# A change to a kernel

A Trainium2 kernel in raw Bass. Each change is traced through the code before it is run; then its result is given, and at the end why.

## The inputs

The reference program's inputs, by name, type and shape:

~~~text
x: float32 [1250, 512]
src: int32 [40000]
dst: int32 [40000]
edge_attr_20: float32 [40000, 20]
edge_attr_3: float32 [40000, 3]
edge_weight: float32 [40000]
L0_gnn_W1: float32 [512, 512]
L0_gnn_b1: float32 [512]
L0_gnn_W2: float32 [512, 512]
L0_gnn_b2: float32 [512]
L1_gnn_W_self1: float32 [512, 512]
L1_gnn_W_neigh1: float32 [512, 512]
L1_gnn_b1: float32 [512]
L1_gnn_W_self2: float32 [512, 512]
L1_gnn_W_neigh2: float32 [512, 512]
L1_gnn_b2: float32 [512]
L2_gnn_W: float32 [512, 512]
L2_gnn_bias: float32 [512]
L3_gnn_W_in2f_s: float32 [128, 128]
L3_gnn_W_in2f_v: float32 [128, 128]
L3_gnn_Wf1: float32 [20, 128]
L3_gnn_bf1: float32 [128]
L3_gnn_Wf2: float32 [128, 768]
L3_gnn_bf2: float32 [768]
L3_gnn_W1_s: float32 [256, 128]
L3_gnn_W1_v: float32 [256, 128]
L3_gnn_W2_s: float32 [128, 128]
L3_gnn_W2_v: float32 [128, 128]
~~~

## The kernel

This version passes the check below. Parts that the changes do not touch are left out, as marked.

~~~python
import math
from contextlib import ExitStack
import numpy as np
import concourse.bass as bass
from concourse import mybir
P = 128
N, D, E = 1250, 512, 40000
NT = (N + P - 1) // P
TAIL = N - (NT - 1) * P
KT = D // P
PIECES = [(0, 512), (512, 512), (1024, N - 1024)]
EP, EJ = 125, 320
LJ = 32
PAIR, SRC = 0, 1
BUCKETS = [NT * NT, NT]
AB = 4
PAIR_CHUNKS = 2 * AB * math.ceil((E + NT * NT * (P - 1)) // P / (2 * AB))
GROUP = 4
USED = (E + NT * (P - 1)) // P
FOURS = math.ceil((USED - 3 * NT) / 4)
LISTS = [(4, FOURS, 0), (2, NT, 80), (1, NT, 96)]
assert FOURS <= 80 and FOURS * 4 + NT * 3 >= USED and NT % 2 == 0
EMPTY = USED
SRC_CHUNKS = 8 * math.ceil((EMPTY + GROUP) / 8)
CHUNKS = [PAIR_CHUNKS, SRC_CHUNKS]
GROUPS = FOURS + NT // 2 + math.ceil(NT / GROUP)
def items_of(g):
    if g < FOURS:
        return [(g, 0, 4)]
    if g < FOURS + NT // 2:
        return [(LISTS[1][2] + 2 * (g - FOURS) + k, 2 * k, 2) for k in range(2)]
    one = GROUP * (g - FOURS - NT // 2)
    return [(LISTS[2][2] + one + k, k, 1) for k in range(min(GROUP, NT - one))]
def items_before(g):
    return sum(len(items_of(k)) for k in range(g)) if isinstance(g, int) else g
def chunks_of(g):
    return sum(n for _, _, n in items_of(g)) if isinstance(g, int) else GROUP
def loads_in(i, s):
    return sum(len(items_of(2 * k + s)) for k in range(i + 1)) if isinstance(i, int) else i + 1
LOOP_TO = (FOURS - 2) // 2
assert 2 * (LOOP_TO - 1) + 3 < FOURS
BLOCKS_J = EJ // LJ
PERM_BLOCKS = [1, 4, 6, 8]
DMA_BLOCKS = [t for t in range(BLOCKS_J) if t not in PERM_BLOCKS]
DMA_COLS = [t * LJ + c for t in DMA_BLOCKS for c in range(LJ)]
PERM_COLS = [j for j in range(EJ) if j // LJ not in DMA_BLOCKS]
PARTS_W = 3
FIELDS = 2 + PARTS_W
RING = 4
HALF_B = 5
STEP = 4
PERM_LAG = 3
PERM_FROM = 2 * LJ // STEP + PERM_LAG
LATE = EJ // STEP - PERM_FROM + 2 * PERM_LAG
LAST = 16
PAIR_COLS, SRC_COLS = 4, 32
STAGED = 4
BURST = 8
FILL = SRC_CHUNKS // 8
assert SRC_CHUNKS % FILL == 0
C_ONE, C_Y, C_R, C_SRC, C_DST = 20, 21, 24, 25, 26
ATT = 21
SIDE = C_DST - ATT
PRODUCTS = 6
AW_COLS = (NT - 1) * N + NT * P
MSG = 8 * P
Y0 = float(1.0 / np.sqrt(4.0 * np.pi))
Y1_SCALE = float(np.sqrt(3.0 / (4.0 * np.pi)))
EPS = 1e-5
STAGES = [("l0_xT", NT), ("l0_up", NT), ("l0_agg", 12), ("l0_down", NT),
# ... lines 71 to 73 left out
NB = 8
def build(nc, x, src, dst, edge_attr_20, edge_attr_3, edge_weight,
# ... lines 76 to 78 left out
    ALU, ACT, AX = mybir.AluOpType, mybir.ActivationFunctionType, mybir.AxisListType
    ds = bass.ds
    pair_table = nc.dram_tensor("pair_table", [P * PAIR_CHUNKS, PAIR_COLS], f32, kind="Internal").ap()
    src_table = nc.dram_tensor("src_table", [P * SRC_CHUNKS, SRC_COLS], f32, kind="Internal").ap()
    records = nc.dram_tensor("records", [EP, EJ * SRC_COLS], f32, kind="Internal").ap()
    z_table = nc.dram_tensor("z_table", [N, D], f32, kind="Internal").ap()
    ctx = ExitStack()
    with ctx:
        def sb(name, shape, dt=f32):
            return ctx.enter_context(nc.sbuf_tensor(name, shape, dt))
        def sem(name):
            return ctx.enter_context(nc.semaphore(name))
        adj_t = sb("adj_t", [P, 2 * AW_COLS])
        adj = adj_t[:, :].rearrange("p (k n) -> p k n", k=2)
        with nc.sbuf_tensor("dense", [P, NT * D + 2 * KT * N], f32) as dense:
            pass
        dense_r = sb("dense_r", [P, NT * D + 2 * KT * N], f32r)
        xb = dense[:, 0:NT * D].rearrange("p (t n) -> p t n", t=NT)
        T1 = dense[:, NT * D:NT * D + KT * N].rearrange("p (k n) -> p k n", k=KT)
        T2 = dense[:, NT * D + KT * N:NT * D + 2 * KT * N].rearrange("p (k n) -> p k n", k=KT)
        xa_t = sb("xa", [P, NT * D])
# ... lines 100 to 102 left out
        PAIR_AT = 7168
# ... lines 104 to 128 left out
        def carve(parts, n, dt=f32):
            words = n if dt != bf16 else (n + 1) // 2
            v = adj_t[0:parts, at[0]:at[0] + words]
            at[0] += words
            return v if dt == f32 else v.bitcast(dt)
# ... lines 134 to 157 left out
        CLEAR_FROM, CLEAR_TO = 6500, EJ * BUCKETS[PAIR] // 2
# ... lines 159 to 171 left out
        assert KT * N <= 5000
        xT0 = adj_t[:, 0:KT * N].rearrange("p (k n) -> p k n", k=KT)
        at[0] = 0
        agg = carve(P, NT * MSG)
        zg = carve(P, 2 * GROUP * D).rearrange("p (s c n) -> p s c n", s=2, c=GROUP)
        recg = carve(P, 2 * GROUP * SRC_COLS).rearrange("p (s c w) -> p s c w", s=2, c=GROUP)
        side = carve(P, 2 * GROUP * SIDE).rearrange("p (s c w) -> p s c w", s=2, c=GROUP)
        dsti = carve(P, 2 * GROUP, i32).rearrange("p (s c) -> p s c", s=2)
        msg = carve(P, GROUP * (MSG + P)).rearrange("p (c n) -> p c n", c=GROUP)
        h32 = carve(P, D)
        att = carve(P, 2 * GROUP * PRODUCTS * ATT, bf16).rearrange("p (s c k w) -> p s c k w", s=2, c=GROUP, k=PRODUCTS)
        att_rest = carve(P, GROUP * ATT).rearrange("p (c w) -> p c w", c=GROUP)
        fT = carve(PRODUCTS * ATT, 2 * D, bf16).rearrange("p (s n) -> p s n", s=2)
        identb = carve(P, P, bf16)
        sp = carve(P, D)
        vy = carve(P, GROUP * P).rearrange("p (c n) -> p c n", c=GROUP)
        oh = carve(P, GROUP * P).rearrange("p (c n) -> p c n", c=GROUP)
        aT = carve(P, 2 * MSG).rearrange("p (s m n) -> p s m n", s=2, m=8)
        wf2_hi, wf2_lo = [dense_r[:, NT * D + 2 * N + k * D:NT * D + 2 * N + (k + 1) * D] for k in range(2)]
        h_hi, h_lo = [dense_r[:, NT * D + KT * N + 2 * k * D:NT * D + KT * N + 2 * (k + 1) * D].rearrange("p (s n) -> p s n", s=2) for k in range(2)]
        ones_r = dense_r[:, NT * D + 3 * N:NT * D + 3 * N + P]
        bf2_r = dense_r[:, NT * D + 3 * N + P:NT * D + 3 * N + P + D]
        svT = T1[:, 1, 0:2 * P].rearrange("p (s n) -> p s n", s=2)
        w1vT = aT[:, 0, 0:2, :]
        assert at[0] <= 2 * AW_COLS
        wl = wring[:, :, :, :].rearrange("p a b c -> p (a b c)")
        wl_at = [0]
        def wcarve(parts, n, dt=f32):
            words = n if dt != bf16 else n // 2
            v = wl[0:parts, wl_at[0]:wl_at[0] + words]
            wl_at[0] += words
            return v if dt == f32 else v.bitcast(dt)
        in_w = wcarve(P, 2 * P).rearrange("p (k n) -> p k n", k=2)
        w1s = wcarve(P, 2 * P).rearrange("p (k n) -> p k n", k=2)
        w1v = wcarve(P, 2 * P).rearrange("p (k n) -> p k n", k=2)
        w2sv = wcarve(P, 2 * P).rearrange("p (k n) -> p k n", k=2)
        wf1_f = wcarve(PRODUCTS * ATT, P)
        wf1_h = wcarve(PRODUCTS * ATT, P, bf16)
        wf1_sb = wcarve(PRODUCTS * ATT, P, bf16)
        part_w = wcarve(PRODUCTS * ATT, 4)
        wf2_sb = wcarve(P, D)
        bf2_f = wcarve(P, D)
        bf2_t = wcarve(P, D)
        bf2_lo = wcarve(P, D)
        half_t = wcarve(P, 1)
        stat = ybuf[:, 0:2 * NT].rearrange("p (k t) -> p k t", k=2)
        wf2_raw = T1[:, 0, 0:D]
        ps = [ctx.enter_context(nc.psum_tensor(f"ps{i}", [P, 512], f32)) for i in range(6)]
        ps67 = ctx.enter_context(nc.psum_tensor("ps67", [P, 1024], f32))
# ... lines 221 to 252 left out
        sq_ready, norm_ready = sem("sq_ready"), sem("norm_ready")
        var_ready, std_ready = sem("var_ready"), sem("std_ready")
        pair_rec_ready = sem("pair_rec_ready")
        ones_ready = sem("ones_ready")
# ... lines 257 to 260 left out
        loops_out = sem("loops_out")
        sel_ready = sem("sel_ready")
        selw_ready = sem("selw_ready")
        blk_done, blk_added = sem("blk_done"), sem("blk_added")
        full = sem("full")
        done = {name: sem("done_" + name) for name, _ in STAGES}
        w_in = [sem(f"w_in{k}") for k in range(2)]
        bias_in, b1_in = sem("bias_in"), sem("b1_in")
        z_out = sem("z_out")
        l3w_in, l3w_ready = sem("l3w_in"), sem("l3w_ready")
        in_w_ready = sem("in_w_ready")
        rec_in = [sem(f"rec_in{k}") for k in range(2)]
        z_in = [[sem(f"z_in{s}{c}") for c in range(GROUP)] for s in range(2)]
        dsti_ready, att_step, side_ready = sem("dsti_ready"), sem("att_step"), sem("side_ready")
        fT_done, fT_ready, u_done, sp_ready, h_ready = sem("fT_done"), sem("fT_ready"), sem("u_done"), sem("sp_ready"), sem("h_ready")
        hi_ready, lo_ready = sem("hi_ready"), sem("lo_ready")
        sp_chain = sem("sp_chain")
        vy_first, vy_chain = sem("vy_first"), sem("vy_chain")
        oh_ready = sem("oh_ready")
        filt_done, msg_a, msg_ready, cmul_ready = sem("filt_done"), sem("msg_a"), sem("msg_ready"), sem("cmul_ready")
        scat_chunk = sem("scat_chunk")
        agg_added = sem("agg_added")
        agg_zero = sem("agg_zero")
        t_done, aT_ready, sv_done, svT_ready, o_done, o_read = sem("t_done"), sem("aT_ready"), sem("sv_done"), sem("svT_ready"), sem("o_done"), sem("o_read")
        act_sv, v_done = sem("act_sv"), sem("v_done")
        wT_done, wT_copied, w12_done, w12_ready = sem("wT_done"), sem("wT_copied"), sem("w12_done"), sem("w12_ready")
        y_ready, out_done = sem("y_ready"), sem("out_done")
        def wait_alone(eng, s, value):
            eng.wait_ge(s, value).then_inc(tick, 1)
        class Chain:
            def __init__(self, eng, s):
                self.eng, self.s, self.n = eng, s, 0
            def __call__(self, ins):
                self.n += 1
                ins.then_inc(self.s, 1)
                self.eng.wait_ge(self.s, self.n)
        first = {}
        total = 0
        for name, count in STAGES:
            first[name] = total
            total += count
        place = [(name, k) for name, count in STAGES for k in range(count)]
        def rows_of(t):
            return P if t < NT - 1 else TAIL
        PAIR_SCATTERED = 16 * len(DMA_COLS) // 2
        SRC_SCATTERED = 16 * EJ // 2
        AB_IT = PAIR_CHUNKS // (2 * AB)
        L3_LOADS = 8 + 2 * PRODUCTS
        block = ctx.enter_context(nc.Block())
        @block.sync
        def _(sp_eng):
# ... lines 312 to 365 left out
            def load_group(i, s):
                g = 2 * i + s
                if not isinstance(i, int) or i > 0:
                    wait_alone(sp_eng, att_step, 4 * (g - 1))
                    wait_alone(sp_eng, side_ready, g - 1)
                    wait_alone(sp_eng, dsti_ready, g - 1)
                for slot, c, n in items_of(g) if isinstance(g, int) else [(g, 0, GROUP)]:
                    at = sp_eng.value_load(src_at[0:1, ds(slot, 1)], min_val=0, max_val=EMPTY * SRC_COLS)
                    sp_eng.dma_start(recg[:, s, c:c + n, :].rearrange("p c w -> p (c w)"),
                                     tsrc[:, ds(at, n * SRC_COLS)]).then_inc(rec_in[s], 16)
# ... lines 376 to 386 left out
            for t in range(NT):
                sp_eng.wait_ge(y_ready, t + 1)
                sp_eng.dma_start(out[t * P:t * P + rows_of(t), :], xa[0:rows_of(t), t, :]).then_inc(out_done, 16)
            sp_eng.wait_ge(out_done, 16 * NT)
        @block.gpsimd
        def _(pool):
            g = nc.gpsimd
            link = Chain(pool, gchain)
            link(g.memset(window[:, :], 0.0))
            link(g.memset(window[:, LJ - 1:LJ], 1.0))
# ... lines 397 to 418 left out
            g.memset(rec0[:, :, C_ONE:C_ONE + 1], 1.0).then_inc(recs_ready, 1)
            pool.wait_ge(pair_rec_ready, 2)
            pool.wait_ge(filled, 16 * (2 + SRC_CHUNKS // FILL))
            for q, j in enumerate(DMA_COLS):
                m, k = q // (2 * BURST), (q // BURST) % 2
                if j % LJ == 0:
                    pool.wait_ge(rows_ready[PAIR], DMA_BLOCKS.index(j // LJ) + 1)
                if q % BURST == 0 and m > 0:
                    pool.wait_ge(pair_scat[k], 16 * BURST * m)
                g.indirect_dma_start(out=pair_table, out_offset=bass.IndirectOffsetOnAxis(ap=rows_i[PAIR][0:EP, j:j + 1].bitcast(u32), axis=0),
                                     in_=pair_rec[:, j, :], in_offset=None).then_inc(pair_scat[k], 16)
            def stage(i, k):
                j = i * (2 * STAGED) + k * STAGED
                pool.dma_start(st_rec[0:EP, k, :], records[:, ds(j * SRC_COLS, STAGED * SRC_COLS)]).then_inc(st_load[k], 16)
                g.tensor_copy(st_idx[0:EP, k, :], rows_i[SRC][0:EP, ds(j, STAGED)]).then_inc(staged, 1)
            def scatter(i, k):
                wait_alone(pool, staged, 2 * i + k + 1)
                wait_alone(pool, st_load[k], 16 * (i + 1))
                for c in range(STAGED):
                    g.indirect_dma_start(out=src_table, out_offset=bass.IndirectOffsetOnAxis(ap=st_idx[0:EP, k, c:c + 1].bitcast(u32), axis=0),
                                         in_=st_rec[0:EP, k, c * SRC_COLS:(c + 1) * SRC_COLS], in_offset=None).then_inc(src_scat[k], 16)
            def turn(i):
                for k in range(2):
                    if not isinstance(i, int) or i > 0:
                        wait_alone(pool, src_scat[k], 16 * STAGED * i)
                    stage(i, k)
                    scatter(i, k)
            pool.wait_ge(rows_ready[SRC], BLOCKS_J)
            pool.wait_ge(rec_out, 16)
            turn(0)
            with pool.Fori(1, EJ // (2 * STAGED)) as i:
                turn(i)
            def split(i, s):
                gi = 2 * i + s
                wait_alone(pool, rec_in[s], 16 * loads_in(i, s))
                if not (isinstance(gi, int) and gi < 2):
                    wait_alone(pool, fT_done, gi - 1)
                x, parts = recg[:, s, :, 0:ATT], att[:, s, :, :, :]
                g.tensor_copy(parts[:, :, 0:3, :], x.unsqueeze(2).to_broadcast([P, GROUP, 3, ATT])).then_inc(att_step, 1)
                wait_alone(pool, att_step, 4 * gi + 1)
                g.tensor_tensor(att_rest, x, parts[:, :, 0, :], ALU.subtract).then_inc(att_step, 1)
                wait_alone(pool, att_step, 4 * gi + 2)
                g.tensor_copy(parts[:, :, 3:5, :], att_rest.unsqueeze(2).to_broadcast([P, GROUP, 2, ATT])).then_inc(att_step, 1)
                wait_alone(pool, att_step, 4 * gi + 3)
                g.tensor_tensor(parts[:, :, 5, :], att_rest, parts[:, :, 3, :], ALU.subtract).then_inc(att_step, 1)
            def gather(i, s, c):
                gi = 2 * i + s
                n = GROUP * gi + c
                if c == 0:
                    wait_alone(pool, rec_in[s], 16 * loads_in(i, s))
                    if not (isinstance(gi, int) and gi < 2):
                        wait_alone(pool, msg_ready, GROUP * (gi - 1))
                        wait_alone(pool, cmul_ready, GROUP * (gi - 1))
                    g.tensor_copy(side[:, s, :, :], recg[:, s, :, ATT:ATT + SIDE]).then_inc(side_ready, 1)
                    g.tensor_copy(dsti[:, s, :], recg[:, s, :, C_DST]).then_inc(dsti_ready, 1)
                    wait_alone(pool, dsti_ready, gi + 1)
                    if isinstance(gi, int) and gi == 0:
                        pool.wait_ge(z_out, 16 * NT)
                if not (isinstance(n, int) and n < 2 * GROUP):
                    wait_alone(pool, msg_ready, n - 2 * GROUP + 1)
                g.indirect_dma_start(out=zg[:, s, c, :], out_offset=None, in_=z_table,
                                     in_offset=bass.IndirectOffsetOnAxis(ap=dsti[:, s, c:c + 1].bitcast(u32), axis=0)).then_inc(z_in[s][c], 16)
            def hidden_lo(i, s):
                gi = 2 * i + s
                wait_alone(pool, hi_ready, gi + 1)
                if not (isinstance(gi, int) and gi < 2):
                    wait_alone(pool, filt_done, GROUP * (gi - 1))
                g.tensor_tensor(h_lo[:, s, :], h32, h_hi[:, s, :], ALU.subtract).then_inc(lo_ready, 1)
            def group(i, s, one=True, two=True):
                nxt = (i, 1) if s == 0 else (i + 1, 0)
                if two:
                    split(i + 1, s)
                if one:
                    count = chunks_of(2 * i + s + 1)
                    gather(*nxt, 0)
                    gather(*nxt, 1)
                    hidden_lo(*nxt)
                    for c in range(2, count):
                        gather(*nxt, c)
            pool.wait_ge(full, first["l2_agg"] + NT)
            g.memset(agg, 0.0).then_inc(agg_zero, 1)
            split(0, 0)
            split(0, 1)
            for c in range(GROUP):
                gather(0, 0, c)
            hidden_lo(0, 0)
            group(0, 0)
            group(0, 1)
            with pool.Fori(1, LOOP_TO) as i:
                group(i, 0)
                group(i, 1)
            for k in range(2 * LOOP_TO, GROUPS):
                group(k // 2, k % 2, one=k + 1 < GROUPS, two=k + 2 < GROUPS)
        @block.tensor
        def _(pe):
            mm = nc.tensor.matmul
            def bank_for(name, k):
                n = first[name] + k
                if n >= NB:
                    before, kb = place[n - NB]
                    pe.wait_ge(done[before], kb + 1)
                return bank[n % NB]
            def agg_T(name, feats, ready, k_of):
                for m in range(KT):
                    for q, (c0, w) in enumerate(PIECES):
                        b = bank_for(name, m * 3 + q)
                        for t in range(NT):
                            if m == 0 and q == 0 and ready is not None:
                                pe.wait_ge(ready, t + 1)
                            last = mm(b[:, 0:w], feats[:, t, m * P:(m + 1) * P], adj[:, k_of, t * N + c0:t * N + c0 + w],
                                      start=t == 0, stop=t == NT - 1)
                        last.then_inc(full, 1)
            def transposed(name, feats, ready):
                for t in range(NT):
                    b, r = bank_for(name, t), rows_of(t)
                    if ready is not None:
                        pe.wait_ge(ready, t + 1)
                    for m in range(KT):
                        last = nc.tensor.transpose(b[:, m * P:m * P + r], feats[0:r, t, m * P:(m + 1) * P], ident[0:r, 0:r])
                    last.then_inc(full, 1)
            def rows_product(name, parts):
                for t in range(NT):
                    b, r = bank_for(name, t), rows_of(t)
                    for a, (lhs, w) in enumerate(parts):
                        for k in range(KT):
                            last = mm(b[0:r, :], lhs[:, k, t * P:t * P + r], w[:, k, :], start=a == 0 and k == 0,
                                      stop=a == len(parts) - 1 and k == KT - 1)
                    last.then_inc(full, 1)
# ... lines 547 to 551 left out
            def at_block(s, t):
                n = HALF_B if s == PAIR else BLOCKS_J
                return bases[s][t // n][:, t % n * BUCKETS[s]:(t % n + 1) * BUCKETS[s]]
            def count_pairs():
                B = BUCKETS[PAIR]
                W = HALF_B * B
                for t in range(BLOCKS_J):
                    b, c0 = counts[t // HALF_B], t % HALF_B * B
                    if t % HALF_B == 0:
                        mm(b[0:LJ, 0:W], zeros_w[0:EP, 0:LJ], zeros_w[0:EP, 0:W], start=True, stop=False)
                    pe.wait_ge(ind_ready[PAIR], t + 1)
                    for j in range(LJ):
                        mm(b[0:LJ, c0:c0 + B], window[0:EP, LJ - 1 - j:2 * LJ - 1 - j], ind[PAIR][:, t * LJ + j, :], start=False, stop=False)
                    if t % HALF_B == HALF_B - 1:
                        mm(b[0:LJ, 0:W], zeros_w[0:EP, 0:LJ], zeros_w[0:EP, 0:W], start=False, stop=True).then_inc(cnt_done[PAIR], 1)
            def column_bases(s):
                B = BUCKETS[s]
                pe.wait_ge(cnt_sb_ready[s], 2 - s)
                for t in range(BLOCKS_J):
                    for t2 in range(t + 1):
                        lhs = tri2[:, :] if t2 == t else onesb[0:LJ, 0:2 * LJ]
                        mm(at_block(s, t)[0:2 * LJ, :], lhs, cnt_sb[s][:, t2 * B:(t2 + 1) * B], start=t2 == 0, stop=t2 == t)
                for t in range(BLOCKS_J):
                    last = mm(totals[s], onesb[0:LJ, :], cnt_sb[s][:, t * B:(t + 1) * B], start=t == 0, stop=t == BLOCKS_J - 1)
                last.then_inc(base_done[s], 1)
            def pair_places(n):
                B = BUCKETS[PAIR]
                b, t, j = bank[4 + n % 2], n * STEP // LJ, n * STEP % LJ
                if n >= 2:
                    pe.wait_ge(pos_read[PAIR], n - 1)
                mm(b[0:EP, 0:STEP * B], trib[0:EP, 0:EP], ind[PAIR][:, n * STEP:(n + 1) * STEP, :].rearrange("p a b -> p (a b)"), start=True, stop=False)
                for c in range(STEP):
                    col = ident2[:, j + c:j + c + 1].to_broadcast([2 * LJ, EP])
                    last = mm(b[0:EP, c * B:(c + 1) * B], col, base_parts[0:2 * LJ, t * B:(t + 1) * B], start=False, stop=c == STEP - 1)
                last.then_inc(pos_done[PAIR], 1)
            def src_places(t):
                b = bank[4 + t % 2]
                if t >= 2:
                    pe.wait_ge(pos_read[SRC], t - 1)
                mm(b[0:EP, 0:LJ * NT], trib[0:EP, 0:EP], ind[SRC][:, t * LJ:(t + 1) * LJ, :].rearrange("p a b -> p (a b)"), start=True, stop=False)
                pe.wait_ge(mask_made, t + 1)
                mm(b[0:EP, 0:LJ * NT], onesb[0:2 * LJ, 0:EP], base_mask[:, t % 2, :, :].rearrange("p j b -> p (j b)"), start=False, stop=True).then_inc(pos_done[SRC], 1)
            def chunk_places():
                tiles = math.ceil(PAIR_CHUNKS / P)
                pe.wait_ge(offs_ready, tiles)
                for t in range(tiles):
                    last = mm(bank[3][0:1, t * P:(t + 1) * P], offcol[:, t:t + 1], ident[:, :], start=True, stop=True)
                last.then_inc(off_done, 1)
            def permute(count):
                for q in range(turned[0], min(turned[0] + count, len(PERM_COLS))):
                    r = q % RING
                    pe.wait_ge(hi_made, q + 1)
                    pe.wait_ge(scaled_made, q + 1)
                    for k in range(FIELDS):
                        last = mm(fields[k][:, 0:PAIR_CHUNKS], scaled[0:EP, r, k, :], oh_hi[0:EP, r, :],
                                  start=q == 0 and k < 3, stop=q == len(PERM_COLS) - 1 and k != 2 and k != 3)
                    last.then_inc(perm_step, 1)
                    turned[0] = q + 1
            def x_transposed(t):
                b, r = bank[2], rows_of(t)
                if t == 0:
                    pe.wait_ge(x_in, 33)
                if t >= 1:
                    pe.wait_ge(done["l0_xT"], t)
                for m in range(KT):
                    last = nc.tensor.transpose(b[:, m * P:m * P + r], xa[0:r, t, m * P:(m + 1) * P], ident[0:r, 0:r])
                last.then_inc(full, 1)
            def x_up(t):
                b, r = bank[3], rows_of(t)
                if t == 0:
                    pe.wait_ge(w_in[0], 16)
                pe.wait_ge(done["l0_xT"], t + 1)
                if t >= 1:
                    pe.wait_ge(done["l0_up"], t)
                for k in range(KT):
                    last = mm(b[0:r, :], xT0[:, k, t * P:t * P + r], wring[:, 0, k, :], start=k == 0, stop=k == KT - 1)
                last.then_inc(full, 1)
# ... lines 629 to 651 left out
            def blocks(i, h):
                for c in range(h * AB, (h + 1) * AB):
                    n = i * (2 * AB) + c
                    if c == h * AB and not (isinstance(i, int) and i == 0):
                        pe.wait_ge(blk_added, n - AB)
                    pe.wait_ge(selw_ready, n + 1)
                    mm(bank[c][:, 0:P], sel_b[:, c, 0, :], sel_b[:, c, 1, :], start=True, stop=True)
                    mm(bank[c][:, P:2 * P], sel_f[:, c, 0, :], sel_f[:, c, 1, :], start=True, stop=True).then_inc(blk_done, 1)
# ... lines 660 to 722 left out
            def attrs_T(i, s):
                gi = 2 * i + s
                pe.wait_ge(att_step, 4 * gi + 4)
                if not (isinstance(i, int) and gi == 0):
                    pe.wait_ge(fT_ready, gi)
                for c in range(GROUP):
                    last = nc.tensor.transpose(fT_bank[:, c * P:(c + 1) * P], att[:, s, c, :, :].rearrange("p k w -> p (k w)"), identb)
                last.then_inc(fT_done, 1)
            def filter_in(i, s):
                gi = 2 * i + s
                pe.wait_ge(fT_ready, gi + 1)
                if not (isinstance(i, int) and gi == 0):
                    pe.wait_ge(h_ready, gi)
                mm(bU, wf1_sb, fT[:, s, :], start=True, stop=True).then_inc(u_done, 1)
            def filter_out(i, s, c):
                n = GROUP * (2 * i + s) + c
                if c == 0:
                    pe.wait_ge(hi_ready, 2 * i + s + 1)
                    pe.wait_ge(lo_ready, 2 * i + s + 1)
                if not (isinstance(n, int) and n < GROUP):
                    pe.wait_ge(msg_ready, n - GROUP + 1)
                e = slice(c * P, (c + 1) * P)
                mm(bW[c], h_hi[:, s, e], wf2_hi, start=True, stop=False)
                mm(bW[c], h_hi[:, s, e], wf2_lo, start=False, stop=False)
                mm(bW[c], h_lo[:, s, e], wf2_hi, start=False, stop=False)
                mm(bW[c], ones_r, bf2_r, start=False, stop=True).then_inc(filt_done, 1)
# ... lines 749 to 762 left out
            def group(i, s, one=True, two=True):
                nxt = (i, 1) if s == 0 else (i + 1, 0)
                count = chunks_of(2 * i + s)
                alone = isinstance(i, int) and 2 * i + s >= FOURS
                if count > 2:
                    filter_out(i, s, 2)
                scatter(i, s, 0)
                if two:
                    attrs_T(i + 1, s)
                if count > 3:
                    filter_out(i, s, 3)
                scatter(i, s, 1)
                if two:
                    filter_in(i + 1, s)
                for c in range(2, count):
                    if one and alone:
                        filter_out(*nxt, c - 2)
                    scatter(i, s, c)
                    if one and not alone:
                        filter_out(*nxt, c - 2)
# ... lines 783 to 807 left out
            def sums_T(t):
                s = t % 2
                if t >= 2:
                    pe.wait_ge(aT_ready, 2 * (t - 1))
                for m in range(8):
                    col = t * MSG + m * P
                    last = nc.tensor.transpose(tbank[s][m // 4][:, (m % 4) * P:(m % 4) * P + P], agg[:, col:col + P], ident[:, :])
                last.then_inc(t_done, 1)
            def mixed(t):
# ... lines 817 to 825 left out
                for m in range(3):
                    for k in range(2):
                        last = mm(obank[s][:, (1 + m) * P:(2 + m) * P], aT[:, s, 2 + 3 * k + m, :], w1v[:, k, :], start=k == 0, stop=k == 1)
                last.then_inc(v_done, 1)
            def outputs(t):
                s = t % 2
                pe.wait_ge(svT_ready, t + 1)
                mm(obank[s][:, 0:P], svT[:, s, :], w2sv[:, 0, :], start=True, stop=True).then_inc(o_done, 1)
# ... lines 834 to 842 left out
        def _(act):
            A = nc.scalar.activation
# ... lines 845 to 852 left out
            def taken(name, k):
                act.wait_ge(full, first[name] + k + 1)
                return bank[(first[name] + k) % NB]
            def copies_T(name, to=T2):
                for t in range(NT):
                    r = rows_of(t)
                    A(to[:, :, t * P:t * P + r], taken(name, t).rearrange("p (k n) -> p k n", k=KT)[:, :, 0:r], ACT.Copy).then_inc(done[name], 1)
            scaled_to = [0]
            def scale(count):
                for q in range(scaled_to[0], min(scaled_to[0] + count, len(PERM_COLS))):
                    r, j = q % RING, PERM_COLS[q]
# ... lines 864 to 875 left out
            act.wait_ge(sq_ready, 1)
            A(tmp_f, tmp_f, ACT.Sqrt).then_inc(norm_ready, 1)
            scale(3)
            for t in range(NT + 1):
# ... lines 880 to 884 left out
                if t:
                    r = rows_of(t - 1)
                    act.wait_ge(full, first["l0_xT"] + 2 * t + (t < NT))
                    A(xa[0:r, t - 1, :], bank[3][0:r, :], ACT.Copy).then_inc(done["l0_up"], 1)
                scale(2)
            scale(len(PERM_COLS))
            def sel_w(i, h):
                for c in range(h * AB, (h + 1) * AB):
                    n = i * (2 * AB) + c
                    act.wait_ge(sel_ready, n + 1)
                    A(sel_f[:, c, 0, :], sel_b[:, c, 0, :], ACT.Copy)
                    A(sel_f[:, c, 1, :], sel_b[:, c, 1, :], ACT.Copy, scale=dense[:, ds(n * PAIR_COLS + (PAIR_AT + 2), 1)]).then_inc(selw_ready, 1)
            for h in range(2):
                sel_w(0, h)
# ... lines 899 to 905 left out
            def roots(a):
                for t in range(NT):
                    r = rows_of(t)
                    act.wait_ge(var_ready, a * NT + t + 1)
                    A(lnt[0:r, 8:9], lnt[0:r, 8:9], ACT.Sqrt).then_inc(std_ready, 1)
            roots(0)
            copies_T("l1_xT")
# ... lines 913 to 925 left out
            def attrs(i, s):
                gi = 2 * i + s
                act.wait_ge(fT_done, gi + 1)
                if not (isinstance(gi, int) and gi < 2):
                    act.wait_ge(u_done, gi - 1)
                A(fT[:, s, :], fT_bank, ACT.Copy).then_inc(fT_ready, 1)
            def softplus_exp(i, s):
                gi = 2 * i + s
                act.wait_ge(u_done, gi + 1)
                if not (isinstance(gi, int) and gi == 0):
                    act.wait_ge(h_ready, gi)
                A(sp, bank[1], ACT.Abs).then_inc(sp_chain, 1)
                act.wait_ge(sp_chain, 2 * gi + 1)
                A(sp, sp, ACT.Exp, scale=-1.0).then_inc(sp_chain, 1)
            def softplus_log(i, s):
                gi = 2 * i + s
                act.wait_ge(sp_chain, 2 * gi + 2)
                A(sp, sp, ACT.Ln, scale=0.5, bias=half_t).then_inc(sp_ready, 1)
            def c_part(i, s, c):
                n = GROUP * (2 * i + s) + c
                act.wait_ge(msg_a, n + 1)
                if not (isinstance(n, int) and n < GROUP):
                    act.wait_ge(scat_chunk, n - GROUP + 1)
                for k in range(3):
                    last = A(msg[:, c, (2 + k) * P:(3 + k) * P], msg[:, c, MSG:MSG + P], ACT.Copy,
                             scale=side[:, s, c, C_Y - ATT + k:C_Y - ATT + k + 1])
                last.then_inc(cmul_ready, 1)
            def hidden_hi(i, s):
                gi = 2 * i + s
                act.wait_ge(h_ready, gi + 1)
                if not (isinstance(gi, int) and gi < 2):
                    act.wait_ge(filt_done, GROUP * (gi - 1))
                A(h_hi[:, s, :], h32, ACT.Copy).then_inc(hi_ready, 1)
            def first_vy(i, s, c):
                n = GROUP * (2 * i + s) + c
                act.wait_ge(z_in[s][c], 16 * (i + 1))
                if c == 0:
                    act.wait_ge(side_ready, 2 * i + s + 1)
                if not (isinstance(n, int) and n < GROUP):
                    act.wait_ge(msg_ready, n - GROUP + 1)
                A(vy[:, c, :], zg[:, s, c, P:2 * P], ACT.Copy, scale=side[:, s, c, C_Y - ATT:C_Y - ATT + 1]).then_inc(vy_first, 1)
            def group(i, s, one=True, two=True):
                nxt = (i, 1) if s == 0 else (i + 1, 0)
                count = chunks_of(2 * i + s)
                first_vy(i, s, 1)
                c_part(i, s, 0)
                if count > 2:
                    first_vy(i, s, 2)
                c_part(i, s, 1)
                if one:
                    hidden_hi(*nxt)
                if two:
                    attrs(i + 1, s)
                if count > 3:
                    first_vy(i, s, 3)
                if count > 2:
                    c_part(i, s, 2)
                if two:
                    softplus_exp(i + 1, s)
                if one:
                    first_vy(*nxt, 0)
                if count > 3:
                    c_part(i, s, 3)
                if two:
                    softplus_log(i + 1, s)
# ... lines 991 to 997 left out
            attrs(0, 1)
            act.wait_ge(w12_done, 1)
            A(w1v, bank[7][:, 0:2 * P].rearrange("p (k n) -> p k n", k=2), ACT.Copy).then_inc(w12_ready, 1)
            hidden_hi(0, 0)
            softplus_exp(0, 1)
            softplus_log(0, 1)
            first_vy(0, 0, 0)
            group(0, 0)
            group(0, 1)
            with act.Fori(1, LOOP_TO) as i:
                group(i, 0)
                group(i, 1)
            for g in range(2 * LOOP_TO, GROUPS):
                group(g // 2, g % 2, one=g + 1 < GROUPS, two=g + 2 < GROUPS)
            def sums(t):
                s = t % 2
                act.wait_ge(t_done, t + 1)
                if t >= 2:
                    act.wait_ge(v_done, t - 1)
                for h in range(2):
                    A(aT[:, s, 4 * h:4 * h + 4, :].rearrange("p m n -> p (m n)"), bank[4 * s + h], ACT.Copy).then_inc(aT_ready, 1)
            def root(t):
                r = rows_of(t)
                act.wait_ge(var_ready, 3 * NT + t + 1)
                link(A(stat[0:r, 1, t:t + 1], stat[0:r, 1, t:t + 1], ACT.Ln))
                A(stat[0:r, 1, t:t + 1], stat[0:r, 1, t:t + 1], ACT.Exp, scale=-0.5).then_inc(std_ready, 1)
            sums(0)
            for t in range(NT):
                s = t % 2
                if t + 1 < NT:
                    sums(t + 1)
                act.wait_ge(sv_done, t + 1)
                if t >= 2:
                    act.wait_ge(svT_ready, t - 1)
                sv = bank[2 + 4 * s]
                spt = sp[:, s * P:(s + 1) * P]
                link(A(spt, sv[:, 0:P], ACT.Abs))
                link(A(spt, spt, ACT.Exp, scale=-1.0))
                A(spt, spt, ACT.Ln, scale=0.5, bias=half_t).then_inc(act_sv, 1)
                if t >= 2:
                    root(t - 2)
            root(NT - 2)
            root(NT - 1)
        @block.vector
        def _(dve):
            v = nc.vector
            link = Chain(dve, chain)
            dve.wait_ge(edges_in, 32)
            for a, tile_f, slot in ((src_i, src_tile, 0), (dst_i, dst_tile, 1)):
                link(v.tensor_scalar(tmp_i, a, 7, None, ALU.arith_shift_right))
# ... lines 1048 to 1060 left out
            def indicators(s, t0, t1):
                j, w, B = slice(t0 * LJ, t1 * LJ), (t1 - t0) * LJ, BUCKETS[s]
                v.tensor_tensor(ind[s][:, j, :], keys[s][:, j].unsqueeze(2).to_broadcast([EP, w, B]),
                                iota[0:EP, 0:B].unsqueeze(1).to_broadcast([EP, w, B]), ALU.is_equal).then_inc(ind_ready[s], 1)
            def bucket_starts(s):
                B, q = BUCKETS[s], 7
                W = BLOCKS_J * B
# ... lines 1068 to 1076 left out
                link(v.tensor_tensor_scan(end_c[:, 0:B], ones_f[:, 0:B], nch_f[:, 0:B], 0.0, ALU.mult, ALU.add))
                link(v.tensor_tensor(start_c[:, 0:B], end_c[:, 0:B], nch_f[:, 0:B], ALU.subtract))
                if s == SRC:
                    link(v.tensor_copy(n_chunks, nch_f[:, 0:B]))
                    link(v.tensor_copy(first_chunk, start_c[:, 0:B]))
                link(v.tensor_scalar(start_c[:, 0:B], start_c[:, 0:B], float(1 << q), None, ALU.mult))
                R = 2 * LJ
# ... lines 1084 to 1090 left out
                v.tensor_copy(base_parts[LJ:R, 0:W], rest[LJ:R, 0:W]).then_inc(base_ready[s], 1)
                v.tensor_tensor(base_parts[0:LJ, 0:W], base_i[0:LJ, 0:W], rest[0:LJ, 0:W], ALU.subtract).then_inc(base_ready[s], 1)
            def chunk_steps():
                for t in range(math.ceil(PAIR_CHUNKS / P)):
                    link(v.tensor_scalar(cmp_w, end_c, chunk_no[:, t:t + 1], None, ALU.is_le))
                    link(v.tensor_tensor(cmp_w, cmp_w, step_w, ALU.mult))
                    v.tensor_reduce(offcol[:, t:t + 1], cmp_w, AX.X, ALU.add).then_inc(offs_ready, 1)
                    dve.wait_ge(offs_ready, t + 1)
            def places(s, n, L):
                B = BUCKETS[s]
                dve.wait_ge(pos_done[s], n + 1)
                if n >= 2:
                    dve.wait_ge(pos_step[s], n - 1)
                pv = prod[n % 2][:, 0:L * B]
                v.tensor_tensor(pv, bank[4 + n % 2][0:EP, 0:L * B],
                                ind[s][:, n * L:(n + 1) * L, :].rearrange("p a b -> p (a b)"), ALU.mult).then_inc(pos_read[s], 1)
                dve.wait_ge(pos_read[s], n + 1)
                v.tensor_reduce(pos_f[:, n * L:(n + 1) * L], pv.rearrange("p (a b) -> p a b", b=B), AX.X, ALU.add).then_inc(pos_step[s], 1)
            def split_places(s, t, by_dma):
                j = slice(t * LJ, (t + 1) * LJ)
                dve.wait_ge(pos_step[s], (t + 1) * (LJ // STEP) if s == PAIR else t + 1)
                link(v.tensor_copy(tmp_i[:, j], pos_f[:, j]))
                link(v.tensor_scalar(tmp2_i[:, j], tmp_i[:, j], P - 1, None, ALU.bitwise_and))
                link(v.tensor_scalar(tmp_i[:, j], tmp_i[:, j], 7, None, ALU.arith_shift_right))
                if by_dma:
                    v.scalar_tensor_tensor(rows_i[s][0:EP, j], tmp2_i[:, j], float(CHUNKS[s]), tmp_i[:, j], ALU.mult, ALU.add).then_inc(rows_ready[s], 1)
                else:
                    link(v.tensor_copy(pos_lo[:, j], tmp2_i[:, j]))
                    link(v.tensor_scalar(tmp_i[:, j], tmp_i[:, j], float(-(PAIR_CHUNKS // 2)), None, ALU.add))
                    link(v.tensor_copy(pos_hi[:, j], tmp_i[:, j]))
# ... lines 1121 to 1134 left out
            def loop_block(t):
                r, c0 = rows_of(t), t * N + t * P
                return adj[0:r, 0, c0:c0 + r], ident[0:r, 0:r]
            def loops_in(t0, t1):
                for t in range(t0, t1):
                    a, i = loop_block(t)
                    link(v.tensor_copy(a, i))
# ... lines 1142 to 1157 left out
            link(v.tensor_copy(w_part[:, 0, :], w_half))
            link(v.tensor_tensor(tmp_f, weight_f, w_part[:, 0, :], ALU.subtract))
            link(v.tensor_copy(w_half, tmp_f))
            link(v.tensor_copy(w_part[:, 1, :], w_half))
            v.tensor_tensor(w_part[:, 2, :], tmp_f, w_part[:, 1, :], ALU.subtract).then_inc(w_parts_ready, 1)
            for n in range(EJ // STEP):
                places(PAIR, n, STEP)
# ... lines 1165 to 1180 left out
            def spread_bases(t):
                if t >= 2:
                    dve.wait_ge(pos_done[SRC], t - 1)
                v.tensor_tensor(base_mask[:, t % 2, :, :], base_parts[0:2 * LJ, t * NT:(t + 1) * NT].unsqueeze(1).to_broadcast([2 * LJ, LJ, NT]),
                                ident2[:, :].unsqueeze(2).to_broadcast([2 * LJ, LJ, NT]), ALU.mult).then_inc(mask_made, 1)
# ... lines 1186 to 1211 left out
            def select(i, c):
                n = i * (2 * AB) + c
                col = n * PAIR_COLS + PAIR_AT
                v.tensor_scalar(sel_b[:, c, 0, :], iotab[:, :], dense[:, ds(col, 1)], None, ALU.is_equal)
                v.tensor_scalar(sel_b[:, c, 1, :], iotab[:, :], dense[:, ds(col + 1, 1)], None, ALU.is_equal).then_inc(sel_ready, 1)
# ... lines 1217 to 1248 left out
            def taken(name, k):
                dve.wait_ge(full, first[name] + k + 1)
                return bank[(first[name] + k) % NB]
            norms = [0]
            def normalise(y, o, r):
                norms[0] += 1
                link(v.bn_stats(lnt[0:r, 0:6], y))
                link(v.bn_aggr(lnt[0:r, 6:8], lnt[0:r, 0:6]))
                v.tensor_scalar(lnt[0:r, 8:9], lnt[0:r, 7:8], EPS, None, ALU.add).then_inc(var_ready, 1)
                dve.wait_ge(std_ready, norms[0])
                link(v.reciprocal(lnt[0:r, 8:9], lnt[0:r, 8:9]))
                return v.tensor_scalar(o, y, lnt[0:r, 6:7], lnt[0:r, 8:9], ALU.subtract, ALU.mult)
# ... lines 1261 to 1273 left out
            def scaled_T(name):
                for m in range(KT):
                    for q, (c0, w) in enumerate(PIECES):
                        v.tensor_tensor(T1[:, m, c0:c0 + w], taken(name, m * 3 + q)[:, 0:w], rdeg[:, c0:c0 + w], ALU.mult).then_inc(done[name], 1)
            def item_table():
                n = len(LISTS) * NT
# ... lines 1280 to 1322 left out
            for q, (c0, w) in enumerate(PIECES):
                link(v.tensor_scalar(rdeg[:, c0:c0 + w], taken("deg", q)[:, 0:w], -1.0, 1.0, ALU.add, ALU.max))
                v.reciprocal(rdeg[:, c0:c0 + w], rdeg[:, c0:c0 + w]).then_inc(done["deg"], 1)
            dve.wait_ge(done["deg"], 3)
            b = taken("slots", 0)
# ... lines 1328 to 1350 left out
            def deinterleave(o, i):
                o = o.rearrange("p (k h f) -> p h f k", k=2, h=2)
                i = i.rearrange("p (h f k) -> p h f k", h=2, k=2)
                for h in range(2):
                    link(v.tensor_copy(o[:, h], i[:, h]))
# ... lines 1356 to 1361 left out
            link(v.tensor_copy(wf1_h, wf1_f))
            link(v.scalar_tensor_tensor(wf1_f, wf1_h, part_w[:, 0:1], wf1_f, ALU.mult, ALU.subtract))
            link(v.tensor_copy(wf1_h, wf1_f))
            link(v.scalar_tensor_tensor(wf1_sb, wf1_h, part_w[:, 2:3], wf1_f, ALU.mult, ALU.subtract))
            deinterleave(wf2_sb, wf2_raw)
            link(v.tensor_copy(wf2_hi, wf2_sb))
            link(v.tensor_tensor(wf2_lo, wf2_sb, wf2_hi, ALU.subtract))
            deinterleave(bf2_f, bf2_t)
            link(v.tensor_scalar(ones_r, pcol[:, :].to_broadcast([P, P]), 2.0, None, ALU.is_lt))
            link(v.tensor_copy(bf2_r, bf2_f))
            link(v.tensor_tensor(bf2_lo, bf2_f, bf2_r, ALU.subtract))
            link(v.tensor_scalar(bf2_lo, bf2_lo, ident[:, 1:2], None, ALU.mult))
            link(v.scalar_tensor_tensor(bf2_r, bf2_r, ident[:, 0:1], bf2_lo, ALU.mult, ALU.add))
            v.memset(stat, 1.0).then_inc(l3w_ready, 1)
            dve.wait_ge(l3w_ready, 2)
            def hidden(i, s):
                gi = 2 * i + s
                dve.wait_ge(sp_ready, gi + 1)
                if not (isinstance(gi, int) and gi == 0):
                    dve.wait_ge(hi_ready, gi)
                    dve.wait_ge(lo_ready, gi)
                v.scalar_tensor_tensor(h32, bank[1], 0.0, sp, ALU.max, ALU.add).then_inc(h_ready, 1)
            def one_hot(i, s, c):
                n = GROUP * (2 * i + s) + c
                if c == 0:
                    dve.wait_ge(side_ready, 2 * i + s + 1)
                if not (isinstance(n, int) and n < GROUP):
                    dve.wait_ge(scat_chunk, n - GROUP + 1)
                v.tensor_scalar(oh[:, c, :], iota[:, :], side[:, s, c, C_SRC - ATT:C_SRC - ATT + 1], side[:, s, c, C_R - ATT:C_R - ATT + 1],
                                ALU.is_equal, ALU.mult).then_inc(oh_ready, 1)
# ... lines 1392 to 1414 left out
            def add_sums(g, k):
                slot, c0, count = items_of(g)[k] if isinstance(g, int) else (g, 0, GROUP)
                off = dve.value_load(src_offs[0:1, ds(slot, 1)], min_val=0, max_val=(NT - 1) * MSG)
                dve.wait_ge(scat_chunk, GROUP * g + c0 + count)
                if isinstance(g, int) and g == 0:
                    dve.wait_ge(agg_zero, 1)
                else:
                    dve.wait_ge(agg_added, items_before(g) + k)
                a = agg[:, ds(off, MSG)]
                v.tensor_tensor(a, a, ps67[:, :], ALU.add).then_inc(agg_added, 1)
            def group(i, s, head=False, tail=False):
                g = 2 * i + s
                ends = {c0 + n: k for k, (_, c0, n) in enumerate(items_of(g))} if isinstance(g, int) else {}
                for c in range(chunks_of(g)):
                    one_hot(i, s, c)
                    messages(i, s, c, nxt=(i if s == 0 else i + 1, 1 - s) if c == 1 and not tail else None)
                    if c == 0 and not head:
                        add_sums(g - 1, len(items_of(g - 1)) - 1 if isinstance(g, int) else 0)
                    if c in ends:
                        add_sums(g, ends[c])
# ... lines 1435 to 1439 left out
                group(i, 1)
            for g in range(2 * LOOP_TO, GROUPS):
                group(g // 2, g % 2, tail=g + 1 == GROUPS)
            add_sums(GROUPS - 1, len(items_of(GROUPS - 1)) - 1)
            def activated(t):
                s = t % 2
                dve.wait_ge(act_sv, t + 1)
                if t >= 2:
                    dve.wait_ge(o_done, t - 1)
                v.scalar_tensor_tensor(svT[:, s, 0:P], bank[2 + 4 * s][:, 0:P], 0.0, sp[:, s * P:(s + 1) * P], ALU.max, ALU.add).then_inc(svT_ready, 1)
            def finish(t):
                s, r = t % 2, rows_of(t)
                dve.wait_ge(o_done, t + 1)
                y, o = xa[0:r, t, :], bank[3 + 4 * s]
                link(v.tensor_tensor(y[:, 0:P], o[0:r, 0:P], y[:, 0:P], ALU.add))
                yv = y[:, P:D].rearrange("p (d i) -> p i d", i=3)
                v.tensor_tensor(yv, o[0:r, P:D].rearrange("p (i d) -> p i d", i=3), yv, ALU.add).then_inc(o_read, 1)
                dve.wait_ge(o_read, t + 1)
                link(v.bn_stats(lnt[0:r, 0:6], y))
                link(v.bn_aggr(stat[0:r, :, t], lnt[0:r, 0:6]))
                v.tensor_scalar(stat[0:r, 1, t:t + 1], stat[0:r, 1, t:t + 1], EPS, None, ALU.add).then_inc(var_ready, 1)
            def normalised(t):
                r = rows_of(t)
                y = xa[0:r, t, :]
                dve.wait_ge(std_ready, 3 * NT + t + 1)
                v.tensor_scalar(y, y, stat[0:r, 0, t:t + 1], stat[0:r, 1, t:t + 1], ALU.subtract, ALU.mult).then_inc(y_ready, 1)
            activated(0)
            for t in range(NT):
                if t + 1 < NT:
                    activated(t + 1)
                finish(t)
                if t:
                    normalised(t - 1)
            normalised(NT - 1)
def kernel(x, src, dst, edge_attr_20, edge_attr_3, edge_weight, L0_gnn_W1, L0_gnn_b1, L0_gnn_W2, L0_gnn_b2,
           L1_gnn_W_self1, L1_gnn_W_neigh1, L1_gnn_b1, L1_gnn_W_self2, L1_gnn_W_neigh2, L1_gnn_b2,
           L2_gnn_W, L2_gnn_bias, L3_gnn_W_in2f_s, L3_gnn_W_in2f_v, L3_gnn_Wf1, L3_gnn_bf1, L3_gnn_Wf2, L3_gnn_bf2,
           L3_gnn_W1_s, L3_gnn_W1_v, L3_gnn_W2_s, L3_gnn_W2_v):
    import concourse.bacc as _bacc
    from concourse.bass_utils import run_bass_kernel_spmd as _run
    given = dict(x=x, src=src, dst=dst, edge_attr_20=edge_attr_20, edge_attr_3=edge_attr_3, edge_weight=edge_weight,
                 l0_w1=L0_gnn_W1, l0_b1=L0_gnn_b1, l0_w2=L0_gnn_W2, l0_b2=L0_gnn_b2,
                 l1_ws1=L1_gnn_W_self1, l1_wn1=L1_gnn_W_neigh1, l1_b1=L1_gnn_b1,
                 l1_ws2=L1_gnn_W_self2, l1_wn2=L1_gnn_W_neigh2, l1_b2=L1_gnn_b2,
                 l2_w=L2_gnn_W, l2_b=L2_gnn_bias, w_in_s=L3_gnn_W_in2f_s, w_in_v=L3_gnn_W_in2f_v,
                 wf1=L3_gnn_Wf1, bf1=L3_gnn_bf1, wf2=L3_gnn_Wf2, bf2=L3_gnn_bf2,
                 w1_s=L3_gnn_W1_s, w1_v=L3_gnn_W1_v, w2_s=L3_gnn_W2_s, w2_v=L3_gnn_W2_v)
    nc = _bacc.Bacc("TRN2", target_bir_lowering=False, num_devices=1)
    arrays, aps = {}, {}
    for name, a in given.items():
        a = np.ascontiguousarray(a)
        arrays["in_" + name] = a
        aps[name] = nc.dram_tensor("in_" + name, a.shape, mybir.dt.from_np(a.dtype), kind="ExternalInput").ap()
    aps["out"] = nc.dram_tensor("out_x", (N, D), mybir.dt.float32, kind="ExternalOutput").ap()
# ... lines 1494 to 1497 left out
~~~

## The check

Each version is built for the chip and then run in the instruction-level simulator with its race detector on. The run must end, and the outputs must be finite and agree with the reference within bounds. A version can fail by a data race, a semaphore race, a deadlock, NaN or inf, wrong values, a read of memory that it has not written, or a refusal by the build. The simulator fills memory that was never written with NaN and refuses most reads of bytes that still belong to an earlier tile.

## Change 1, to the kernel above

~~~diff
--- before.py
+++ after.py
@@ -193,6 +193,7 @@
         bf2_r = dense_r[:, NT * D + 3 * N + P:NT * D + 3 * N + P + D]
         svT = T1[:, 1, 0:2 * P].rearrange("p (s n) -> p s n", s=2)
         w1vT = aT[:, 0, 0:2, :]
+        rstd, rtmp = [T1[:, 1, 2 * P + 16 * k:2 * P + 16 * k + NT] for k in range(2)]
         assert at[0] <= 2 * AW_COLS
         wl = wring[:, :, :, :].rearrange("p a b c -> p (a b c)")
         wl_at = [0]
@@ -282,7 +283,7 @@
         agg_added = sem("agg_added")
         agg_zero = sem("agg_zero")
         t_done, aT_ready, sv_done, svT_ready, o_done, o_read = sem("t_done"), sem("aT_ready"), sem("sv_done"), sem("svT_ready"), sem("o_done"), sem("o_read")
-        act_sv, v_done = sem("act_sv"), sem("v_done")
+        act_sv, v_done, guessed, refined = sem("act_sv"), sem("v_done"), sem("guessed"), sem("refined")
         wT_done, wT_copied, w12_done, w12_ready = sem("wT_done"), sem("wT_copied"), sem("w12_done"), sem("w12_ready")
         y_ready, out_done = sem("y_ready"), sem("out_done")
         def wait_alone(eng, s, value):
@@ -509,6 +510,13 @@
                 group(i, 1)
             for k in range(2 * LOOP_TO, GROUPS):
                 group(k // 2, k % 2, one=k + 1 < GROUPS, two=k + 2 < GROUPS)
+            for t in range(NT - 2):
+                pool.wait_ge(guessed, t + 1)
+                r, w = rstd[:, t:t + 1], rtmp[:, t:t + 1]
+                link(g.tensor_tensor(w, r, r, ALU.mult))
+                link(g.tensor_tensor(w, w, stat[:, 1, t:t + 1], ALU.mult))
+                link(g.tensor_scalar(w, w, -0.5, 1.5, ALU.mult, ALU.add))
+                g.tensor_tensor(r, r, w, ALU.mult).then_inc(refined, 1)
         @block.tensor
         def _(pe):
             mm = nc.tensor.matmul
@@ -1019,8 +1027,11 @@
             def root(t):
                 r = rows_of(t)
                 act.wait_ge(var_ready, 3 * NT + t + 1)
-                link(A(stat[0:r, 1, t:t + 1], stat[0:r, 1, t:t + 1], ACT.Ln))
-                A(stat[0:r, 1, t:t + 1], stat[0:r, 1, t:t + 1], ACT.Exp, scale=-0.5).then_inc(std_ready, 1)
+                if t < NT - 2:
+                    link(A(rstd[0:r, t:t + 1], stat[0:r, 1, t:t + 1], ACT.Ln))
+                    A(rstd[0:r, t:t + 1], rstd[0:r, t:t + 1], ACT.Exp, scale=-0.5).then_inc(guessed, 1)
+                else:
+                    A(rstd[0:r, t:t + 1], stat[0:r, 1, t:t + 1], ACT.Sqrt).then_inc(std_ready, 1)
             sums(0)
             for t in range(NT):
                 s = t % 2
@@ -1461,8 +1472,12 @@
             def normalised(t):
                 r = rows_of(t)
                 y = xa[0:r, t, :]
-                dve.wait_ge(std_ready, 3 * NT + t + 1)
-                v.tensor_scalar(y, y, stat[0:r, 0, t:t + 1], stat[0:r, 1, t:t + 1], ALU.subtract, ALU.mult).then_inc(y_ready, 1)
+                if t < NT - 2:
+                    dve.wait_ge(refined, t + 1)
+                else:
+                    dve.wait_ge(std_ready, 3 * NT + t - (NT - 2) + 1)
+                    link(v.reciprocal(rstd[0:r, t:t + 1], rstd[0:r, t:t + 1]))
+                v.tensor_scalar(y, y, stat[0:r, 0, t:t + 1], rstd[0:r, t:t + 1], ALU.subtract, ALU.mult).then_inc(y_ready, 1)
             activated(0)
             for t in range(NT):
                 if t + 1 < NT:
~~~

### Trace

1. Hunks in order.
 - Names: `rstd, rtmp`, two [P, NT] fp32 views of `T1[:, 1, ...]` starting at columns 256 and 272.
 - Semaphores: `guessed`, `refined`.
 - Pool: after its L3 groups, four [P, 1] operations per t in `range(NT - 2)`, with `gchain` through `link`. It waits `guessed` and increments `refined`.
 - ScalarE `root`: writes `rstd` instead of `stat[.., 1, t]`. It uses Ln/Exp with `guessed` for t < 8, and Sqrt with `std_ready` for t = 8, 9.
 - VectorE `normalised`: waits `refined` for t < 8. For t = 8, 9 it waits `std_ready` at a shifted value, then takes a reciprocal in place. It multiplies by `rstd`.

2. Where do the new bytes lie? NT = ceil(1250/128) = 10, TAIL = 98, NT*D = 5120, and `T1` row 1 starts at word 5120 + 1250 = 6370. `svT` takes 6370..6625. `rstd` takes 6626..6635, and `rtmp` takes 6642..6651. `wf2_raw` takes 5120..5631. `wf2_hi` starts at 5120 + 2500 = 7620, and `wf2_lo` ends at 8644. `ones_r` starts at 5120 + 3750 = 8870 and `bf2_r` ends at 9510. `h_hi` starts at 5120 + 5000 = 10120. The two views are disjoint from each other and from every printed L3 view of this tensor. Width: 16 columns of pitch hold 10, and 282 < 1250. No SBUF is allocated.

3. Is an older access to words 6626..6651 unordered with the new writes? The old printed users include the dense-layer `T1` writes on VectorE (`scaled_T`) and TensorE products that read them; those products end in `full`. Pair data starts at `PAIR_AT` = 7168, above these words. The first ScalarE write stands behind `act.wait_ge(var_ready, 3 * NT + t + 1)`, incremented by `finish(t)`. That comes after VectorE has passed the dense layers and the whole L3 group loop. Pool writes `rtmp` only after `guessed`, which is behind that same wait. The dense readers are therefore far upstream. Some left-out lines load and turn weights, but setup closes with `dve.wait_ge(l3w_ready, 2)`, before this phase. No printed access that overlaps is unordered with the new writes.

4. Who writes `rstd` before Pool reads it? For t = 0: ScalarE Ln writes `rstd[0:128, 0:1]`, `link` increments and waits, Exp rewrites it in place, and its completion increments `guessed` to 1. Pool waits `guessed >= 1`. Pool reads all 128 partitions while ScalarE wrote `0:r`. For t = 0..7, `rows_of(t)` is 128, so the reads are covered. Tile 9, with 98 rows, never goes to Pool. The partial-row suspicion ends at the bound `range(NT - 2)`.

5. Is `stat[:, 1, t]` the right value, and stable, when Pool reads it? `finish(t)` writes it with `bn_aggr` under `link`, then adds EPS and increments `var_ready`. ScalarE waits on that increment, and then raises `guessed`, so Pool is ordered after VectorE through ScalarE. The former in-place Ln/Exp is gone, so the column keeps var + eps. Later `finish` calls write only columns `[:, :, t']` with t' different; the addresses are separate words. The read is ordered.

6. Pool arithmetic for one column: w = r*r; w = w*v; w = -0.5*w + 1.5; r = r*w. That is r(1.5 - 0.5 v r²), the Newton step for v^(-1/2). The start is exp(-0.5 ln v). The ScalarE page gives Exp errors of hundreds of ULP, so the start is close and the step shrinks the error. The result is finite and at least as good as before.

7. Chaining on Pool: each of the first three operations is followed by `self.eng.wait_ge(self.s, self.n)`. The Trainium skill's GPSIMD engine reference says consecutive Pool instructions are no barrier between cores; here each dependent pair has a completion wait anyway. The fourth operation has `refined` and no self-wait. Next trip t = 1 uses columns 1 of both views, and nothing on Pool touches column 0 again. Does `link` still count correctly after the loops? The printed `Fori` bodies use `wait_alone` and other semaphores, never `link`, so `n` matches the dynamic count. Lines 397 to 418 are left out.

8. Operand legality: all Pool operands are SBUF fp32 [128, 1], from `ybuf` and `T1`, with no PSUM. `tensor_scalar` with two immediates and `tensor_tensor` are ordinary elementwise forms. Sqrt on SBUF and `v.reciprocal` are already used in `roots` and `normalise`. The two-input starts are all at partition 0. New locals `r`, `w`, `t` do not shadow `g` or `link`.

9. Semaphore counts.
 - `std_ready`: three earlier `normalise` rounds give 30, the base both old and new code name as `3 * NT`. `root(8)` gives 31, `root(9)` gives 32. VectorE waits at t = 8 for 30 + 8 - 8 + 1 = 31, and at t = 9 for 32. They match, and one engine increments in order.
 - `guessed`: 1..8 from ScalarE, waited on 1..8. `refined`: 1..8 from Pool, waited on 1..8. Every value is reached by one ordered increment sequence.
 - Total semaphores grow by two. The core has 256, of which some are reserved; the printed list is below that, though some declarations are left out.

10. Does the longer route lock? VectorE iteration t = 1: `activated(2)`, `finish(1)`, `normalised(0)` waiting `refined >= 1`. Pool needs `guessed >= 1` from `root(0)`, in ScalarE iteration 2, after `sums(3)` and `act_sv` = 3. `sums(3)` needs `t_done >= 4` and `v_done >= 2`. The old `std_ready` wait at this spot required the same `root(0)`. `act_sv` = 3, needed by `activated(2)`, precedes `root(0)` in ScalarE order. Part of `mixed` is left out, but TensorE gained no wait. Middle, t = 5: `normalised(4)` needs `root(4)` in ScalarE iteration 6; same shape. End: iteration 9 runs `root(7)`, the last guessed one, then `root(8)` and `root(9)`. VectorE iteration 9 waits std 31 in `normalised(8)`; `root(8)` needs `var_ready` 39, from `finish(8)`, already past. `root(9)` needs 40 from `finish(9)`, ahead of `normalised(8)`. Pool reaches its loop once its L3 gathers end, and those need nothing from this phase. No cycle forms.

11. The last two tiles: ScalarE writes sqrt(v) to `rstd[0:r, t]` with `std_ready`; VectorE waits, inverts in place under `link`, then uses it. Rows are `0:r` on both sides, 128 and 98. Is the scalar read stale? The `link` wait on VectorE's reciprocal closes the same-engine read-after-write that the VectorE page warns about. For t < 8 the multiply reads after `refined`.

12. Outputs: `y_ready` still rises once per tile in order, so the sync engine's DMA of tile t is unchanged. The Ln-to-Sqrt switch needs another table load; it costs time only.

13. Weighing. No count, ordering, coverage or legality fault was found. The riskiest new access is Pool's read-modify-write of `rstd[:, t]` between ScalarE and VectorE. `pool.wait_ge(guessed, t + 1)` and `dve.wait_ge(refined, t + 1)` close it. Residual risk sits in left-out uses of `T1` row 1 and left-out `gchain` users. The forecast is a pass.

Verdict before the run: it passes the check (chance of passing: 90 in 100).

### Result

The version passed the check. It also gave the right result on a Trainium2 chip.

## Why change 1 passed

A near version failed with a semaphore race:

~~~text
SemaphoreRace: Activation (I-8195) increments semaphore 152:std_ready from 38 to 39 and is not ordered after DVE (I-12187)'s wait for it >= 38, which can be met by Pool (I-1879) (incremented it to 38) and also by this update: on hardware the wait may pass after either.
~~~

From that version to this one:

~~~diff
--- before.py
+++ after.py
@@ -284,5 +284,5 @@
         agg_zero = sem("agg_zero")
         t_done, aT_ready, sv_done, svT_ready, o_done, o_read = sem("t_done"), sem("aT_ready"), sem("sv_done"), sem("svT_ready"), sem("o_done"), sem("o_read")
-        act_sv, v_done, guessed = sem("act_sv"), sem("v_done"), sem("guessed")
+        act_sv, v_done, guessed, refined = sem("act_sv"), sem("v_done"), sem("guessed"), sem("refined")
         wT_done, wT_copied, w12_done, w12_ready = sem("wT_done"), sem("wT_copied"), sem("w12_done"), sem("w12_ready")
         y_ready, out_done = sem("y_ready"), sem("out_done")
@@ -517,5 +517,5 @@
                 link(g.tensor_tensor(w, w, stat[:, 1, t:t + 1], ALU.mult))
                 link(g.tensor_scalar(w, w, -0.5, 1.5, ALU.mult, ALU.add))
-                g.tensor_tensor(r, r, w, ALU.mult).then_inc(std_ready, 1)
+                g.tensor_tensor(r, r, w, ALU.mult).then_inc(refined, 1)
         @block.tensor
         def _(pe):
@@ -1473,6 +1473,8 @@
                 r = rows_of(t)
                 y = xa[0:r, t, :]
-                dve.wait_ge(std_ready, 3 * NT + t + 1)
-                if t >= NT - 2:
+                if t < NT - 2:
+                    dve.wait_ge(refined, t + 1)
+                else:
+                    dve.wait_ge(std_ready, 3 * NT + t - (NT - 2) + 1)
                     link(v.reciprocal(rstd[0:r, t:t + 1], rstd[0:r, t:t + 1]))
                 v.tensor_scalar(y, y, stat[0:r, 0, t:t + 1], rstd[0:r, t:t + 1], ALU.subtract, ALU.mult).then_inc(y_ready, 1)
~~~

The weakest place is the handover at tiles 7 and 8, where `rstd` stops coming from Pool and comes straight from ScalarE. In the near version both engines raised `std_ready`: Pool from 31 to 38 for tiles 0 to 7, ScalarE to 39 and 40 for tiles 8 and 9. `root(8)` waits for `var_ready` but for nothing from Pool. Its Sqrt could therefore increment while Pool was still refining tile 7. The message names exactly this pair: Activation's step from 38 to 39 and Pool's to 38, either of which can meet VectorE's wait for 38. VectorE could then multiply by a column 7 not yet refined; the effect on values was not run.

Here Pool ends with `.then_inc(refined, 1)` and `dve.wait_ge(refined, t + 1)` counts 1 to 8 from Pool alone. After the earlier rounds' 30, `std_ready` gets only ScalarE's 31 and 32, met by `3 * NT + t - (NT - 2) + 1`. The rule comes from the message: a wait must not be satisfiable by an increment from another engine that is ordered neither after the wait nor after the increments that the wait counts.

The values hold too: Pool's chain has a `link` wait after each dependent step, and `stat[:, 1, t]` keeps variance plus EPS, since ScalarE now writes `rstd`.

The trace in hindsight. The forecast was right. Step 9 decided it: it counted `std_ready` to 31 and 32 from ScalarE alone, and `guessed` and `refined` to 8 from one engine each, which is what the near version lacked. Steps 4 and 5 closed the data handover, and step 10 the waiting order. Steps 3, 7 and 10 rested partly on left-out lines: uses of `T1` row 1, the start of the Pool code, and part of `mixed`. The pass settles these in the simulator, and the chip run gave the right result.

To carry over. When part of a loop's results starts coming from another engine, list for each semaphore which engines increment it, and check whether one engine's later increment can stand in for the other's missing one. At the switch-over tile, separate semaphores with recounted wait values, as here, keep each wait tied to its own producer.
